# A change to a kernel

A Trainium2 kernel in Tile. Each change is traced through the code before it is run; then its result is given, and at the end why.

## The inputs

From the reference program:

~~~python
kernel_name = 'mk_cond_resid_d1_seqx_r4_d36b50'
def setup_inputs(seed: int=0):
    np.random.seed(seed)
    _w = jnp.asarray
    def _rec_inputs():
        import jax
        import jax.numpy as jnp
        _rk = jax.random.key(seed)
        x = -0.0005207 + 1.001 * jax.random.normal(jax.random.fold_in(_rk, 1), (8, 512, 256), jnp.float32)
        _lenS = 512 - jax.random.randint(jax.random.fold_in(_rk, 7), (8,), 0, max(1, 512 // 4) + 1, jnp.int32)
        _lenS2 = 512 - jax.random.randint(jax.random.fold_in(_rk, 8), (8,), 0, max(1, 512 // 4) + 1, jnp.int32)
        fside_Bx8_0 = jax.random.uniform(jax.random.fold_in(_rk, 11), (8, 8), jnp.float32, 0.0, 0.556406)
        condB_sharedgateprob = jax.random.uniform(jax.random.fold_in(_rk, 12), (8,), jnp.float32, 0.0, 0.794948)
        return (x, fside_Bx8_0, condB_sharedgateprob)
    x, fside_Bx8_0, condB_sharedgateprob = _rec_inputs()
    def _L0_cond_setup():
        import jax, jax.numpy as jnp
        import numpy as np
        E, B, S, D, F = (8, 2, 256, 256, 1024)
        key = jax.random.key(seed)
        ks = jax.random.split(key, 9)
        sc_d = 1.0 / np.sqrt(D)
        sc_f = 1.0 / np.sqrt(F)
        hidden_states = jax.random.normal(ks[0], (B, S, D), dtype=jnp.float32)
        gating_probs = jax.nn.softmax(jax.random.normal(ks[1], (B, E), dtype=jnp.float32), axis=-1)
        shared_gate_prob = jax.nn.sigmoid(jax.random.normal(ks[2], (B, 1), dtype=jnp.float32))
        Wg = jax.random.normal(ks[3], (E, D, F), dtype=jnp.float32) * sc_d
        Wu = jax.random.normal(ks[4], (E, D, F), dtype=jnp.float32) * sc_d
        Wd = jax.random.normal(ks[5], (E, F, D), dtype=jnp.float32) * sc_f
        Sg = jax.random.normal(ks[6], (D, F), dtype=jnp.float32) * sc_d
        Su = jax.random.normal(ks[7], (D, F), dtype=jnp.float32) * sc_d
        Sd = jax.random.normal(ks[8], (F, D), dtype=jnp.float32) * sc_f
        return {'hidden_states': hidden_states, 'gating_probs': gating_probs, 'shared_gate_prob': shared_gate_prob, 'Wg': Wg, 'Wu': Wu, 'Wd': Wd, 'Sg': Sg, 'Su': Su, 'Sd': Sd}
    _L0_cond_all = _L0_cond_setup()
    _L0_cond_in = {k: v for k, v in _L0_cond_all.items() if k in ('Wg', 'Wu', 'Wd', 'Sg', 'Su', 'Sd')}
    del _L0_cond_all
    return {'x': x, 'fside_Bx8_0': fside_Bx8_0, 'condB_sharedgateprob': condB_sharedgateprob, 'L0_cond_Wg': _L0_cond_in['Wg'], 'L0_cond_Wu': _L0_cond_in['Wu'], 'L0_cond_Wd': _L0_cond_in['Wd'], 'L0_cond_Sg': _L0_cond_in['Sg'], 'L0_cond_Su': _L0_cond_in['Su'], 'L0_cond_Sd': _L0_cond_in['Sd']}
~~~

## The kernel

This version passes the check below. Parts that the changes do not touch are left out, as marked.

~~~python
# ... lines 1 to 5 stand in the diff
from concourse.bass import ts
from concourse.masks import make_identity
from concourse._compat import with_exitstack
F32 = mybir.dt.float32
# ... lines 10 to 15 stand in the diff
    tc: tile.TileContext,
    x: bass.AP,
    gates: bass.AP,
    shared_gate: bass.AP,
    Wg: bass.AP,
    Wu: bass.AP,
    Wd: bass.AP,
    Sg: bass.AP,
    Su: bass.AP,
    Sd: bass.AP,
# ... lines 26 to 32 stand in the diff
    HF = S // 2
# ... lines 34 to 39 stand in the diff
    def cof(r, s):
        return CI[r] + 0.5 * s
    def pick(t, a, b=None):
        if b is None:
            return t[:, a : a + 1]
        step = b - a
# ... lines 46 to 52 stand in the diff
    hpool = pool("h", 6)
    apool = pool("ap", 1)
    spool = pool("s", 3)
    dpool = pool("d", 3)
    xxpool = pool("xx", 3)
    vpool = pool("V", 2)
# ... lines 59 to 74 stand in the diff
            gt.rearrange("p b e -> p (b e)"),
            gates.rearrange("b e -> (b e)").partition_broadcast(P),
        )
        ac.dma_start(sgt, shared_gate.partition_broadcast(P))
    def make_coef():
        rest = const.tile([P, B], F32, name="rest")
        gp.tensor_scalar(rest, sgt, -1.0, 1.0, ALU.mult, ALU.add)
        for e in range(E):
            gp.tensor_tensor(coef[:, e, :], gt[:, :, e], rest, ALU.mult)
        gp.tensor_copy(coef[:, E, :], sgt)
    def weights(e):
        return (Wg[e], Wu[e], Wd[e]) if e < E else (Sg, Su, Sd)
    class Unit:
        pass
    units = []
    for h in range(NH):
        for e in range(NE):
            u = Unit()
            u.n, u.h, u.e = len(units), h, e
            u.opens, u.closes = e == 0, e == NE - 1
            u.name = f"{h}_{e}"
            u.x, u.hub, u.rows, u.cols, u.h_, u.X, u.Ud, u.Wd, u.V = {}, {}, {}, {}, {}, {}, {}, {}, {}
            u.chain = {}
# ... lines 98 to 115 stand in the diff
        sp.dma_start(rawd[:, i], w[i])
    def make_ad(u, i):
        c = CI[i]
        a, A = rawd[:, i, :, 0], rawd[:, i, :, 1]
        if c == 0.0:
            return
        if c not in (1.0, -1.0):
            tmp = fpool.tile([P, 2, P], F32, tag="tmp", name=f"ad{u.name}_{i}", bufs=1)
            ac.mul(tmp, a, c)
            a, c = tmp, 1.0
        gp.tensor_tensor(A, A, a, ALU.add if c == 1.0 else ALU.subtract)
    def d_forms(u, key):
        i, j = SPS[key]
        d = CI[i] - CI[j]
        U = dpool.tile([P, 2, P], F32, tag="ud", name=f"ud{u.name}_{key}")
        W = dpool.tile([P, 2, 2, P], F32, tag="wd", name=f"wd{u.name}_{key}")
        gp.tensor_tensor(U, rawd[:, i, :, 1], rawd[:, j, :, 1], ALU.subtract)
        a = [rawd[:, n, :, 0] for n in (i, j)]
        if d != 1.0:
            for n in range(2):
                ac.mul(W[:, n], a[n], d)
                a[n] = W[:, n]
        gp.tensor_tensor(W[:, 0], U, a[0], ALU.subtract)
        gp.tensor_tensor(W[:, 1], a[1], U, ALU.subtract)
        u.Ud[key], u.Wd[key] = U, W
    class Batch:
        def __init__(self, u, name):
            self.u, self.name = u, name
            key, kind = name[:-1], name[-1]
            self.key, self.kind = key, kind
            if kind == "s":
                r = int(key)
                self.pairs = (((r, 1), (r, 0)),)
            else:
                i, j = SPS[key]
                self.ij = i, j
                if kind == "a":
                    self.pairs = (((i, 0), (j, 0)), ((i, 1), (j, 1)))
                else:
                    self.pairs = (((i, 1), (j, 0)), ((i, 0), (j, 1)))
# ... lines 156 to 172 stand in the diff
                    ac.mul(W, a, b.d[0])
                    a = W
            else:
                for k in range(2):
                    ac.mul(W[:, k], a[:, k], b.d[k])
                a = W
            if n == 0:
                gp.tensor_tensor(W, b.U, a, ALU.subtract)
            else:
                gp.tensor_tensor(W, a, b.U, ALU.subtract)
    def half(t, s):
        return t[:, s * HF : (s + 1) * HF]
    def x_forms(b, v, bb, xt):
        if b.kind == "a":
            (i, _), (j, _) = b.pairs[0]
            ve.tensor_sub(v, xt[i][:, 0], xt[j][:, 0])
            if b.d[0] != 1.0:
                ac.mul(v, v, 1.0 / b.d[0])
            ve.tensor_add(bb[:, 0], v, xt[j][:, 1])
            gp.tensor_tensor(bb[:, 1], v, xt[i][:, 1], ALU.add)
            return
        for n in range(b.n):
            (i, si), (j, sj) = b.pairs[n]
            ve.tensor_sub(half(v, n), half(xt[i][:, 0], si), half(xt[j][:, 0], sj))
            if b.d[n] != 1.0:
                ac.mul(half(v, n), half(v, n), 1.0 / b.d[n])
            ve.tensor_add(half(bb[:, 0], n), half(v, n), half(xt[j][:, 1], sj))
            gp.tensor_tensor(half(bb[:, 1], n), half(v, n), half(xt[i][:, 1], si), ALU.add)
    def x_v(b):
        b.v = fpool.tile([P, S], F32, tag="v", name=f"v{b.full}")
        if (b.u.h, b.name) in xs:
            sp.dma_start(b.v[:, : b.n * HF], xs[b.u.h, b.name][:, 0])
    def x_b(b):
        b.b = fpool.tile([P, 2, S], F32, tag="b", name=f"b{b.full}")
        at = b.u.h, b.name
        if at in xs:
            sp.dma_start(b.b[:, :, : b.n * HF], xs[at][:, 1:3])
        else:
            x_forms(b, b.v, b.b, {r: xhub[0, r] for r in range(NI) if (0, r) in xhub})
            to = xs[at] = dram.tile([P, 3, b.n * HF], F32, tag=f"xs{at[0]}_{at[1]}", name=f"xs{at[0]}_{at[1]}")
            sp.dma_start(to[:, 0], b.v[:, : b.n * HF])
            sp.dma_start(to[:, 1:3], b.b[:, :, : b.n * HF])
    def new_bank(m, name):
        return ps_g.tile([P, S], F32, tag=f"g{m}", name=name)
    def two(t):
        return t.rearrange("p (s c) -> p s c", s=2)
    def cells(t, b, m, which):
        return t[:, :, which[0]] if b.kind == "s" else pick(t[:, m], *which)
    def seed(b, m):
        if b.kind == "s" and m == 0:
            return
        bank = b.bank1[m] = new_bank(m, f"c1_{b.full}_{m}")
        ac.copy(two(bank), cells(Pt, b, m, b.J))
        ve.tensor_sub(two(bank), two(bank), cells(Pt, b, m, b.I))
    def products(b, bank, w, rhs, m):
        for n in range(2):
            one = (w[:, 0, n], half(rhs, 0)) if b.kind == "s" else (w[:, n, m], half(rhs, n))
            pe.matmul(half(bank, n), *one, start=False, stop=True, skip_group_check=True)
    def R1(b, m):
        products(b, b.bank1[1 if b.kind == "s" else m], b.U, b.v, m)
    def open_other(b, m):
        if b.kind == "s" and m == 0:
            return
        bank = b.bank1[m]
        other = b.other[m] = new_bank(0 if b.kind == "s" else m, f"c0_{b.full}_{m}")
        ve.tensor_sub(two(other), cells(Dt, b, m, b.J), two(bank))
    def silu(b, key, at):
        b.sg[key] = spool.tile([P, S], F32, tag="sg", name=f"sg{b.full}{key}")
        ac.activation(b.sg[key][:, : at.shape[-1]], at, AF.Silu)
    def feature(b, key, to, up, row):
        u = b.u
        one = b.kind == "s"
        ve.scalar_tensor_tensor(
            to, half(b.sg[key], 0) if one else two(b.sg[key]),
            coef[:, u.e, NI * u.h + row : NI * u.h + row + 1],
            up if one else two(up), ALU.mult, ALU.mult,
        )
    def R2(b, m, n):
        u = b.u
        k = 1 if b.kind == "s" else m
        bank = b.bank1[k] if n else b.other[k]
        products(b, bank, b.W[:, n], b.b[:, n], m)
        if n == 1:
            ve.tensor_add(two(bank), two(bank), cells(Dt, b, m, b.I))
        if b.kind == "s":
            row = int(b.key)
            silu(b, n, half(bank, 0))
            feature(b, n, sums[:, u.rows[row], 2 - n], half(bank, 1), row)
# ... lines 261 to 264 left out
        if (b.key, n) not in u.h_:
            u.h_[b.key, n] = hpool.tile([P, 4, HF], F32, tag="h", name=f"h{n}_{b.full}")
        slots = (0, 3) if b.kind == "a" else (2, 1) if n == 0 else (1, 2)
        feature(b, n, pick(u.h_[b.key, n], *slots), bank, b.ij[1 - n])
        if n == 1 and b.kind == "b":
            jobs.extend((u, what, G[0] + DELAY[b.key], job) for what, job in make_sums(u, b.key))
    class Hub:
        def __init__(self, u, r):
            self.u, self.r = u, r
            self.bank, self.sg = {}, {}
            self.full = f"{u.name}_{r}"
            self.kind, self.n = "h", 2
    def x_hub(hub):
        at = hub.u.h, hub.r
        if hub.u.n > 1:
            xhub[at] = xpool.tile([P, 2, S], F32, tag="x", name=f"x{hub.full}")
            sp.dma_start(xhub[at], xd[at])
        hub.x = xhub[at]
    def P_step(hub, m):
        r = hub.r
# ... lines 285 to 291 stand in the diff
    def Q_step(hub, m):
# ... lines 293 to 299 stand in the diff
            silu(hub, "d", bank)
        else:
            u.rows[r] = free_sums.pop(0)
            feature(hub, "d", pick(sums[:, u.rows[r]], 0, 3), bank, r)
        ac.copy(Dt[:, m, 2 * r : 2 * r + 2], two(bank))
    acc = {}
    jobs = []
    def tile_of(key):
        acc[key] = apool.tile([P, S], F32, tag=f"acc{key[0]}{key[1]}", name=f"acc{key[0]}{key[1]}_{key[2]}")
        return acc[key]
    def put(key, bank, s):
        if key not in acc:
            if s == 1.0:
                ac.copy(tile_of(key), bank)
            else:
                ac.mul(tile_of(key), bank, s)
        elif s == 1.0:
            ve.tensor_add(acc[key], bank, acc[key])
        elif s == -1.0:
            ve.tensor_sub(acc[key], acc[key], bank)
        else:
            ve.scalar_tensor_tensor(acc[key], bank, s, acc[key], ALU.mult, ALU.add)
    def flush(u, n):
        while any(job[0] is u and n in job[1] for job in jobs):
            jobs.pop(0)[-1]()
    def make_X(u, key):
        for g in range(2):
            X = u.X[key, g] = xxpool.tile([P, 2, HF], F32, tag="xx", name=f"X{key}{g}_{u.name}")
            ve.tensor_sub(X, group(u.h_[key, 1], g), group(u.h_[key, 0], g))
    vd = {}
    def v_tile(u, key):
        v = vpool.tile([P, S], F32, tag="V", name=f"V{key}_{u.name}")
        if not u.opens:
            sp.dma_start(v, vd[key])
        return v
    def add_V(u, key, v, bank):
        if u.closes:
            return ve.tensor_add(bank, bank, v)
        if u.opens:
# ... lines 339 to 346 stand in the diff
    BY_DMA = ("12", "13", "23")
    def make_sums(u, key):
        i, j = SPS[key]
        h0, h1 = u.h_[key, 0], u.h_[key, 1]
        if key in BY_DMA:
            def both(n, l, t):
                gp.dma_start(
                    pick(sums, n, l), t.unsqueeze(1).to_broadcast([P, 2, 4, HF]), accum_op=ALU.add
                )
            for (n, l, t) in ((i, j, h0), (j, i, h1)):
                yield (("p", n), ("q", l)), partial(both, u.rows[n], u.cols[l], t)
            return
        todo = [("q", j, h0), ("q", i, h1), ("p", i, h0), ("p", j, h1)]
        todo.sort(key=lambda job: (job[1], job[0] == "p"))
        for what, n, t in todo:
            if what == "p":
                to = at = u.rows[n]
            elif n in u.cols:
                to = at = u.cols[n]
            else:
                to, at = free_sums.pop(0), u.rows[n]
                u.cols[n] = to
            yield ((what, n),), partial(add, sums[:, to], sums[:, at], t)
    def group(t, g):
        return t[:, 2 * g : 2 * g + 2]
    def d_stage(u, what, key, k):
        if what in "rts":
            i, j = SPS[key]
            d = CI[i] - CI[j]
            if what == "r":
                u.chain[key] = ps_o.tile([P, S], F32, tag=f"po{k}", name=f"ch{key}_{u.name}")
# ... lines 378 to 390 left out
            if what == "r":
                put(("B", j, u.h), bank, 1.0)
                make_X(u, key)
                u.V[key] = v_tile(u, key)
            elif what == "t":
                put(("B", i, u.h), bank, -1.0)
            else:
                add_V(u, key, u.V[key], bank)
            if what == "s" and u.closes:
                put(("b", i, u.h), bank, 1.0 / d)
                put(("b", j, u.h), bank, -1.0 / d)
                put(("B", i, u.h), bank, 1.0)
                done.add((u.h, key))
        else:
            i = key
            flush(u, (what, i))
            bank = ps_o.tile([P, S], F32, tag=f"po{k}", name=f"{what}{i}_{u.name}")
            name = ("b" if what == "p" else "B"), i, u.h
            full = name in acc and what == "p"
            if full:
                ac.copy(bank, acc[name])
            at = u.rows[i] if what == "p" else u.cols[i]
            for g in range(2):
                pe.matmul(
                    two(bank), rawd[:, i, g, 0 if what == "p" else 1], group(sums[:, at], g),
# ... lines 416 to 419 left out
            if full:
                ac.copy(acc[name], bank)
            else:
                put(name, bank, 1.0)
            free_sums.append(at)
            if u.closes:
                done.add((u.h, what, i))
        if u.closes:
            for n in range(NI):
                need = {(u.h, "p", n), (u.h, "q", n)} | {(u.h, k) for k, v in SPS.items() if n in v}
                if need <= done and (u.h, n) not in closed:
                    closed.add((u.h, n))
                    close_row(u.h, n)
        yield
    done, closed = set(), set()
    def residual(u, r):
        xt = u.hubs[r].x
        b, Bt = acc["b", r, u.h], acc["B", r, u.h]
        ve.tensor_add(b, b, xt[:, 0])
        if CI[r] != 0.0:
            ve.scalar_tensor_tensor(Bt, xt[:, 0], CI[r], Bt, ALU.mult, ALU.add)
        for s in range(2):
            c = cof(r, s)
            if c != 0.0:
                ve.scalar_tensor_tensor(half(b, s), half(xt[:, 1], s), c, half(b, s), ALU.mult, ALU.add)
            ve.scalar_tensor_tensor(
# ... lines 446 to 477 left out
    def turn_rows(r):
        xt = xhub[0, r] = xpool.tile([P, 2, S], F32, tag="x", name=f"x0_{r}")
        for k in (1, 0):
            pt = ps_o.tile([P, S], F32, tag=f"po{k}", name=f"pt{r}_{k}")
            at = pt.rearrange("d (l t h) -> d t h l", l=4, h=32)
# ... lines 483 to 487 left out
            for s in range(2):
# ... lines 489 to 491 left out
                else:
                    ve.scalar_tensor_tensor(
                        half(xt[:, 0], s), half(xt[:, 1], s), -c, half(pt, s), ALU.mult, ALU.add
                    )
        xd[0, r] = dram.tile([P, 2, S], F32, tag=f"xd0_{r}", name=f"xd0_{r}")
        sp.dma_start(xd[0, r], xt)
    BATCHES = [k + c for k in SPS for c in "ab"] + [f"{r}s" for r in range(NI)]
    def prepare(h):
        for r in range(NI):
            to = xd[h, r] = dram.tile([P, 2, S], F32, tag=f"xd{h}_{r}", name=f"xd{h}_{r}")
            rows = xpool.tile([P, 2, S], F32, tag="x", name=f"xin{h}_{r}")
            at = x[NI * h + r].rearrange("(c r t) d -> r t c d", r=32, t=NT)
            for k in (1, 0):
                for q in range(4):
                    sp.dma_start(
                        rows[ts(q, 32), k].rearrange("r (t c d) -> r t c d", t=NT, d=32),
                        at[:, :, :, ts(4 * k + q, 32)],
# ... lines 509 to 511 left out
            both = xpool.tile([P, 2, S], F32, tag="x", name=f"xt{h}_{r}")
            ve.transpose(both[:, 1], rows[:, 1])
            yield
            ve.transpose(both[:, 0], rows[:, 0])
            for s in range(2):
                c = cof(r, s)
                if c != 0.0:
                    y = half(both[:, 0], s)
                    ve.scalar_tensor_tensor(y, half(both[:, 1], s), -c, y, ALU.mult, ALU.add)
            yield
            sp.dma_start(to, both)
            yield
        for name in BATCHES:
            b = Batch(units[NE * h], name)
            to = dram.tile([P, 3, b.n * HF], F32, tag=f"xs{h}_{name}", name=f"xs{h}_{name}")
            at = {}
            for n in sorted({p[0] for q in b.pairs for p in q}):
                at[n] = xpool.tile([P, 2, S], F32, tag="x", name=f"xf{h}_{name}_{n}")
                sp.dma_start(at[n], xd[h, n])
            yield
            yield
            for n in range(b.n):
                (i, si), (j, sj) = b.pairs[n]
                v = half(at[j][:, 0], sj)
                b0, b1 = half(at[j][:, 1], sj), half(at[i][:, 1], si)
                ve.tensor_sub(v, half(at[i][:, 0], si), v)
                ac.mul(v, v, 1.0 / b.d[n])
                ve.tensor_add(b0, b0, v)
                ve.tensor_add(b1, b1, v)
                for k, t in enumerate((v, b0, b1)):
                    sp.dma_start(half(to[:, k], n), t)
# ... lines 543 to 545 left out
    def touch_banks():
        zero = const.tile([P, P], mybir.dt.bfloat16, name="zero")
        ve.memset(zero, 0.0)
        warm = const.tile([P, 1], F32, name="warm")
        ac.activation(warm, ident[:, 0:1], AF.Silu)
        for pl, tag, n in ((ps_g, "g0", 3), (ps_g, "g1", 3), (ps_o, "po0", 1), (ps_o, "po1", 1)):
            for k in range(n):
                bank = pl.tile([P, S], F32, tag=tag, name=f"touch{tag}{k}")
                pe.matmul(
                    bank.rearrange("p (n f) -> p n f", f=P), zero,
                    zero.unsqueeze(1).to_broadcast([P, S // P, P]), start=True, stop=True,
                )
    SEQ = "01a 01b h2 02a 2s 02b 12a h3 12b 3s 03a 03b 13a h0' 13b 0s' 23a h1' 23b 1s'".split()
    items = []
    def item(u, what):
        if what[0] == "h":
            hub = Hub(u, int(what[1]))
            u.hubs[hub.r] = hub
            items.append(hub)
        else:
            items.append(Batch(u, what))
    for u in units:
        u.hubs = {}
    for what in ("h0", "0s", "h1", "1s"):
        item(units[0], what)
    for u in units:
        u.first = len(items)
        for what in SEQ:
            if what[-1] == "'":
                if u.n + 1 < len(units):
                    item(units[u.n + 1], what[:-1])
            else:
                item(u, what)
    EVEN = "r23' t23' s23' r01 t01 s01 r02 t02 s02 r03 t03 s03 q0".split()
    ODD = "p1' q1' p2' q2' p3' q3' r12 t12 s12 p0 r13 t13 s13".split()
    PERIOD = 100.0
    stages = []
    for u in units + [None]:
        n = len(units) if u is None else u.n
        for k in range(26):
            what = (EVEN, ODD)[k % 2][k // 2]
            v = n - 1 if what[-1] == "'" else n
            if 0 <= v < len(units) and (u is not None or what[-1] == "'"):
                stages.append((n, k, units[v], what[0], what[1:].rstrip("'")))
    base = {}
    G = [0]
# ... lines 592 to 599 stand in the diff
    LEAD = 2
    def d_events(n, k, u, what, key):
        if what == "r":
            i, j = SPS[key]
            if key == "01":
                load = (0, 1)
            else:
                load = {"02": (2,), "03": (3,)}.get(key, ())
            for i in load:
                make_ad(u, i)
            d_forms(u, key)
    dpos = [0]
    lpos = [0]
    def run_d(limit):
        while True:
            if not running:
                if not queue or queue[0][0] not in base or place(queue[0][0], queue[0][1], 0) > limit:
                    return
                n, k, u, what, key = queue.pop(0)
                running.append((d_stage(u, what, key, k % 2), n, k))
                next(running[0][0])
                continue
            gen, n, k = running[0]
            if place(n, k, 1) > limit:
                return
            next(gen)
            running.pop()
    AHEAD = {"01": 4}
    def ahead_d(limit):
        while lpos[0] < len(stages):
            n, k, u, what, key = stages[lpos[0]]
            if n not in base or place(n, k, 0) - AHEAD.get(key, 8) > limit:
# ... lines 632 to 635 left out
    for u in units:
        for i, k in ((0, 0), (1, 4), (2, 8), (3, 12)):
            loads.append((u.n, k, u, i))
    cpos = [0]
    def load_ahead(limit):
        while cpos[0] < len(loads):
            n, k, u, i = loads[cpos[0]]
            if n not in base or place(n, k, 0) > limit:
                return
            load_d(u, i)
            cpos[0] += 1
    prep = [None, 0]
    next_job = [0]
    TURN_AT = {0: 1, 4: 2, 5: 3}
    def tick():
# ... lines 651 to 656 stand in the diff
            jobs.pop(0)[-1]()
            next_job[0] = g + 1.5
        if prep[0] is not None and g >= prep[1]:
            next(prep[0], None)
            prep[1] = g + 6
    def begin(k):
        it = items[k]
        for u in units:
            if u.first == k:
                base[u.n] = G[0]
                if u.n == 1:
# ... lines 668 to 689 stand in the diff
        it = items[k]
        if it.kind == "h":
            P_step(it, m)
        elif it.kind != "s" or m == 1:
            R1(it, m)
        else:
            return
        tick()
    def seeded(b, m):
        if b is not None and b.kind != "h":
            seed(b, m)
    def opened(b, m):
        if b is not None and b.kind != "h":
            open_other(b, m)
    load_raw(units[0], 0)
    load_gates()
    touch_banks()
    for r in range(NI):
# ... lines 708 to 713 stand in the diff
    x_hub(items[0])
    u_form(items[1])
    w_form(items[1])
    x_v(items[1])
    for m in range(2):
        P_step(items[0], m)
    for k, it in enumerate(items):
        begin(k)
        nxt, then = (items[k + n] if k + n < len(items) else None for n in (1, 2))
        if it.kind == "h":
            for m in range(2):
                Q_step(it, m)
                tick()
                if k == 0 and m == 0:
                    seeded(nxt, 1)
                pre(k + 1, m)
                opened(nxt, m)
# ... lines 731 to 733 left out
        else:
            one = it.kind == "s"
            for m in range(2):
                pre(k + 1, m)
                if nxt is not None and nxt.kind == "s":
                    opened(nxt, m)
                if one:
                    opened(nxt, m)
                    R2(it, 1, m)
                    seeded(then, m)
                    tick()
                    continue
                R2(it, m, 0)
                seeded(then, m)
                tick()
                R2(it, m, 1)
                if nxt is not None and nxt.kind != "s":
                    opened(nxt, m)
                tick()
    base[len(units)] = G[0]
# ... lines 754 to 760 stand in the diff
    "condB_sharedgateprob",
    "L0_cond_Wg",
    "L0_cond_Wu",
    "L0_cond_Wd",
    "L0_cond_Sg",
    "L0_cond_Su",
    "L0_cond_Sd",
]
_OUTS = [((8, 512, 256), "float32")]
def kernel(**inputs):
    import numpy as _np
    import concourse.bacc as _bacc
    import concourse.tile as _tile
    from concourse import mybir as _mybir
    from concourse.bass_utils import run_bass_kernel_spmd as _run
    nc = _bacc.Bacc("TRN2", target_bir_lowering=False, num_devices=1)
    arrays, args = {}, []
    for name in _INS:
        a = _np.ascontiguousarray(inputs[name])
        arrays[f"in_{name}_dram"] = a
        args.append(nc.dram_tensor(f"in_{name}_dram", a.shape, _mybir.dt.from_np(a.dtype), kind="ExternalInput").ap())
    for i, (shape, dtype) in enumerate(_OUTS):
        dt = _mybir.dt.from_np(_np.dtype(dtype))
        args.append(nc.dram_tensor(f"out_{i}_dram", shape, dt, kind="ExternalOutput").ap())
    with _tile.TileContext(nc) as tc:
        kernel_body(tc, *args)
    r = _run(nc, [arrays], core_ids=[0])
    got = tuple(r.results[0][f"out_{i}_dram"] for i in range(len(_OUTS)))
    return got[0]
~~~

## The check

Each version is built for the chip and then run in the instruction-level simulator with its race detector on. The run must end, and the outputs must be finite and agree with the reference within bounds. A version can fail by a data race, a semaphore race, a deadlock, NaN or inf, wrong values, a read of memory that it has not written, or a refusal by the build. The simulator fills memory that was never written with NaN and refuses most reads of bytes that still belong to an earlier tile. Tile gives a tile its slot at its first write; tiles of one tag take their slots in the order in which the code first writes them, while other ready work may be reordered; a deadlock over slots is found when the kernel is built. The race detector takes semaphore waits and drains, with what follows from them, as order. Queue order serves between TensorE's matmuls and transposes, except in the row-tile case below; on another engine it does not order a compute instruction's write after an earlier compute instruction's read, whatever the distance. It also counts as data races, when nothing orders them, two engines on one PSUM bank and 32-partition quadrant, reads included; two matmuls from different row tiles of one tiling mode into one bank and quadrant; and two Pool instructions in which different Q7 cores both read or both write the same 16 partitions, the cores being counted from each operand's start partition. A wait on an engine's compute instruction covers its earlier compute instructions. Most reads of SBUF or PSUM bytes last written under another tensor's name are refused, padding included.

## Change 1, to the kernel above

~~~diff
--- before.py
+++ after.py
@@ -1,5 +1,8 @@
+import bisect
+import re
 from contextlib import ExitStack
 from functools import partial
+import numpy as np
 import concourse.bass as bass
 import concourse.tile as tile
 from concourse import mybir
@@ -10,6 +13,304 @@
 AF = mybir.ActivationFunctionType
 ALU = mybir.AluOpType
 PSUM = bass.MemoryType.PSUM
+class Buf:
+    def __init__(self, plan, pool, shape, dtype, name, tag=None, bufs=None, psum=False):
+        self.plan, self.pool, self.args = plan, pool, (shape, dtype)
+        self.kw = {"name": name, **({"tag": tag} if tag else {}), **({"bufs": bufs} if bufs else {})}
+        self.psum, self.name = psum, name
+        self.ring = None
+        if tag is not None and bufs:
+            self.ring = plan.rings.setdefault((id(pool), tag), Ring(bufs))
+        self.last, self.readers, self.ops = {}, {}, []
+        self.number = None
+        self.tile = None
+        n = 1
+        for k in shape[1:]:
+            n *= k
+        if psum:
+            at = np.zeros(n, np.int32)
+        else:
+            at = np.arange(n, dtype=np.int32) // 128
+        parts = 1 if psum else 4
+        at = at[None] + np.arange(parts, dtype=np.int32)[:, None] * (n // 128 + 1)
+        self.shadow = at.reshape([parts, *shape[1:]])
+    def real(self):
+        if self.tile is None:
+            self.tile = self.pool.tile(*self.args, **self.kw)
+        return self.tile
+class Ring:
+    def __init__(self, bufs):
+        self.bufs, self.tiles = bufs, []
+        self.next, self.free = 0, [0.0] * bufs
+class View:
+    def __init__(self, buf, shadow, steps):
+        self.buf, self.shadow, self.steps = buf, shadow, steps
+        self._cells = None
+    @property
+    def shape(self):
+        return (128, *self.shadow.shape[1:])
+    def __getitem__(self, at):
+        at = at if isinstance(at, tuple) else (at,)
+        at = tuple(slice(x.start, x.start + x.size) if isinstance(x, bass.DynSlice) else x for x in at)
+        first = at[0]
+        parts = self.buf.shadow.shape[0]
+        if first != slice(None):
+            first = slice(0, 1) if parts == 1 else slice(first.start // 32, -(-first.stop // 32))
+        return View(self.buf, self.shadow[(first, *at[1:])], [*self.steps, ("__getitem__", (at,), {})])
+    def _later(self, what, a, kw):
+        v = View(self.buf, self.shadow, [*self.steps, (what, a, kw)])
+        v._cells = self.cells()
+        return v
+    def rearrange(self, *a, **kw):
+        v = self._later("rearrange", a, kw)
+        left, right = (re.findall(r"\([^)]*\)|\w+", side) for side in a[0].split("->"))
+        names, sizes = [], []
+        for item, n in zip(left, self.shape):
+            parts = item.strip("()").split()
+            known = [kw.get(p) for p in parts]
+            rest = n
+            for x in known:
+                rest //= x or 1
+            names += parts
+            sizes += [rest if x is None else x for x in known]
+        sizes[0] = self.shadow.shape[0]
+        shadow = self.shadow.reshape(sizes)
+        if not any("(" in item for item in right):
+            v.shadow = shadow.transpose([names.index(n) for n in right])
+            v._cells = None
+        return v
+    def unsqueeze(self, *a):
+        return self._later("unsqueeze", a, {})
+    def to_broadcast(self, *a):
+        return self._later("to_broadcast", a, {})
+    def size(self):
+        n = 1
+        for k in self.shadow.shape[1:]:
+            n *= k
+        return n
+    def run(self):
+        n = 1
+        for k, step in zip(self.shadow.shape[:0:-1], self.shadow.strides[:0:-1]):
+            if step != 4 * n:
+                break
+            n *= k
+        return 4 * n
+    def cells(self):
+        if self._cells is None:
+            self._cells = np.unique(self.shadow).tolist()
+        return self._cells
+    def real(self):
+        t = self.buf.real()
+        for what, a, kw in self.steps:
+            t = getattr(t, what)(*a, **kw)
+        return t
+class Op:
+    __slots__ = (
+        "n", "engine", "took", "hold", "call", "before", "after", "tiles", "bufs", "lock", "left",
+        "ready", "slack", "start", "end", "work", "soon",
+    )
+class Plan:
+    AFTER = {"DVE": 35.0, "ACT": 35.0, "POOL": 80.0, "PE": 55.0, "SP": 30.0}
+    def __init__(self):
+        self.ops, self.rings = [], {}
+    def pool(self, pool, psum=False, bufs=1):
+        return PlannedPool(self, pool, psum, bufs)
+    def add(self, engine, took, hold, call, writes, reads, lock=False, work=None):
+        op = Op()
+        op.n, op.engine, op.took, op.hold, op.call = len(self.ops), engine, took, hold, call
+        op.before, op.after, op.tiles, op.bufs, op.lock, op.work = set(), [], [], set(), lock, work
+        for v, write in [(v, True) for v in writes] + [(v, False) for v in reads]:
+            buf = v.buf
+            op.bufs.add(buf)
+            if buf.number is None and buf.ring is not None:
+                ring = buf.ring
+                buf.number = len(ring.tiles)
+                ring.tiles.append(buf)
+            for c in v.cells():
+                last = buf.last.get(c)
+                if last is not None:
+                    op.before.add(last)
+                if write:
+                    op.before.update(buf.readers.get(c, ()))
+        for v in reads:
+            for c in v.cells():
+                v.buf.readers.setdefault(c, []).append(op)
+        for v in writes:
+            for c in v.cells():
+                v.buf.last[c] = op
+                v.buf.readers[c] = []
+        op.before.discard(op)
+        for buf in op.bufs:
+            buf.ops.append(op)
+        for b in op.before:
+            b.after.append(op)
+        op.tiles = [buf for buf in op.bufs if buf.ring is not None]
+        self.ops.append(op)
+        return op
+    def slacks(self):
+        t = 0.0
+        for op in self.ops:
+            if op.engine == "PE":
+                op.slack = t
+                t += op.hold
+            else:
+                op.slack = None
+        end = t + 20000.0
+        later = {}
+        for ring in self.rings.values():
+            for k in range(ring.bufs, len(ring.tiles)):
+                first = ring.tiles[k].ops[0]
+                for op in ring.tiles[k - ring.bufs].ops:
+                    if op is not first:
+                        later.setdefault(op.n, []).append(first)
+        for op in reversed(self.ops):
+            s = end if op.slack is None else op.slack
+            for nxt in op.after + later.get(op.n, []):
+                if nxt.n > op.n:
+                    s = min(s, nxt.slack - op.took - self.AFTER[nxt.engine])
+            op.slack = s
+    def order(self):
+        self.slacks()
+        engines = ("PE", "DVE", "ACT", "POOL", "SP")
+        free = dict.fromkeys(engines, 0.0)
+        waiting = {e: [] for e in engines}
+        accessed = {}
+        for op in self.ops:
+            op.left = len(op.before)
+            op.ready = 0.0
+            if not op.left:
+                waiting[op.engine].append(op)
+        for ring in self.rings.values():
+            for buf in ring.tiles:
+                accessed[buf] = len(buf.ops)
+        lock_free, lock_by = 0.0, None
+        rings = {True: 0.0, False: 0.0}
+        heavy = []
+        done = []
+        while len(done) < len(self.ops):
+            best = None
+            for e in engines:
+                found = None
+                could = []
+                for op in waiting[e]:
+                    t = max(op.ready, free[e])
+                    new = [buf for buf in op.tiles if buf.number >= buf.ring.next]
+                    if any(buf.number > buf.ring.next or not buf.ring.free for buf in new):
+                        continue
+                    t = max([t, *(buf.ring.free[0] for buf in new)])
+                    wait = op.lock and lock_by != e and lock_free > t
+                    could.append((lock_free if wait else t, wait, op))
+                if could:
+                    first = min(c[0] for c in could)
+                    found = min(
+                        (c for c in could if c[0] <= first + (1300.0 if c[1] else 1.0)),
+                        key=lambda c: (c[2].slack + 2 * (c[0] - first), c[2].n),
+                    )
+                if found is not None and (best is None or found[0] < best[0]):
+                    best = found
+            if best is None:
+                raise ValueError("the plan is stuck")
+            t, _, op = best
+            e = op.engine
+            waiting[e].remove(op)
+            op.start = t
+            for buf in op.tiles:
+                if buf.number == buf.ring.next:
+                    buf.ring.free.pop(0)
+                    buf.ring.next += 1
+            free[e] = t + op.hold
+            if op.work is not None:
+                own = op.work[1]
+                begin = max(t + (1000.0 if not own else 2200.0), rings[own])
+                if own:
+                    fin = begin + op.work[0] / 0.72
+                    heavy.append((begin, fin))
+                    del heavy[:-8]
+                    op.end = fin + 1500.0
+                else:
+                    left, at = op.work[0], begin
+                    for a, b in heavy:
+                        if b <= at or left <= 0:
+                            continue
+                        if at < a:
+                            d = min(left, a - at)
+                            left, at = left - d, at + d
+                        if left > 0:
+                            d = min(left, (b - at) * op.work[2])
+                            left, at = left - d, at + d / op.work[2]
+                    fin = at + left
+                    op.end = fin + 900.0
+                rings[own] = fin
+            else:
+                op.end = t + op.took
+            if op.lock:
+                lock_free, lock_by = t + op.hold, e
+            done.append(op)
+            for buf in op.bufs:
+                if buf in accessed:
+                    accessed[buf] -= 1
+                    if not accessed[buf]:
+                        bisect.insort(buf.ring.free, max(o.end for o in buf.ops) + 40.0)
+            for nxt in op.after:
+                nxt.left -= 1
+                if nxt.engine == e and op.work is None:
+                    at = t + op.hold if e == "PE" else op.end
+                else:
+                    at = op.end + self.AFTER[nxt.engine]
+                nxt.ready = max(nxt.ready, at)
+                if not nxt.left:
+                    waiting[nxt.engine].append(nxt)
+        return done
+class PlannedPool:
+    def __init__(self, plan, pool, psum, bufs):
+        self.plan, self.pool, self.psum, self.bufs = plan, pool, psum, bufs
+    def tile(self, shape, dtype, name, tag=None, bufs=None):
+        n = bufs or self.bufs
+        buf = Buf(self.plan, self.pool, list(shape), dtype, name, tag, n if tag else None, self.psum)
+        return View(buf, buf.shadow, [])
+class Engine:
+    PSUM = {"DVE": (160.0, 1.03, 83.0), "ACT": (164.0, 0.836, 94.0)}
+    SBUF = {"DVE": (141.0, 1.043, 83.0), "ACT": (191.0, 0.848, 94.0), "POOL": (186.0, 2.12, 44.0)}
+    def __init__(self, plan, name, real):
+        self._plan, self._name, self._real = plan, name, real
+    def __getattr__(self, what):
+        def called(*a, **kw):
+            views = [x for x in (*a, *kw.values()) if isinstance(x, View)]
+            out = a[0]
+            writes = [out] if isinstance(out, View) else []
+            reads = [v for v in views if v is not out]
+            def call():
+                r = [x.real() if isinstance(x, View) else x for x in a]
+                k = {n: x.real() if isinstance(x, View) else x for n, x in kw.items()}
+                return getattr(self._real, what)(*r, **k)
+            return self._note(what, call, out, writes, reads, kw)
+        return called
+    def _note(self, what, call, out, writes, reads, kw):
+        e = self._name
+        if what == "dma_start":
+            v = writes[0] if writes else reads[0]
+            run = min([kw.pop("run", 4096), *(x.run() for x in (*writes, *reads))])
+            size = v.size() * 512 * v.shadow.shape[0] / v.buf.shadow.shape[0]
+            run = max(32, min(4096, run))
+            one = {4096: 159.0, 2048: 84.0, 1024: 46.0, 512: 27.0}.get(run, max(9.0, run * 0.042))
+            heavy = "accum_op" in kw
+            if heavy:
+                one *= 2.06
+            work = size / run / 16 * one
+            hold = 1190.0 if e == "POOL" else 320.0 if run >= 1024 else 580.0
+            share = one / (one + 328.0)
+            return self._plan.add(e, 2500.0 + work, hold, call, writes, reads, False, (work, e == "POOL", share))
+        n = out.size()
+        if e == "PE":
+            if what == "transpose":
+                return self._plan.add(e, 275.0, 110.0, call, writes, reads)
+            n = 1.6667 * n
+            return self._plan.add(e, n + 165.0, n + 5.0, call, writes, reads)
+        psum = any(v.buf.psum for v in (*writes, *reads))
+        a, b, c = self.PSUM[e] if psum else self.SBUF[e]
+        took = a + b * n
+        lock = not psum and what not in ("transpose", "memset") and (e == "POOL" or len(reads) > 1)
+        return self._plan.add(e, took, took - c, call, writes, reads, lock)
 @with_exitstack
 def kernel_body(
     ctx: ExitStack,
@@ -26,7 +327,13 @@
     out: bass.AP,
 ):
     nc = tc.nc
-    gp, ve, ac, pe, sp = nc.gpsimd, nc.vector, nc.scalar, nc.tensor, nc.sync
+    plan = Plan()
+    gp, ve, ac, pe, sp = (
+        Engine(plan, name, real)
+        for name, real in (
+            ("POOL", nc.gpsimd), ("DVE", nc.vector), ("ACT", nc.scalar), ("PE", nc.tensor), ("SP", nc.sync)
+        )
+    )
     B, S, D = x.shape
     E, _, F = Wg.shape
     P = 128
@@ -34,6 +341,7 @@
     NT = S // P
     NE = E + 1
     NI = 4
+    NR = 5
     NH = B // NI
     CI = (0.0, 1.0, -1.0, 2.0)
     SPS = {"01": (1, 0), "02": (0, 2), "12": (1, 2), "03": (3, 0), "13": (3, 1), "23": (3, 2)}
@@ -46,7 +354,8 @@
         stop = b + (1 if step > 0 else -1)
         return t[:, a : (None if stop < 0 else stop) : step]
     def pool(name, bufs=1, **kw):
-        return ctx.enter_context(tc.tile_pool(name=name, bufs=bufs, **kw))
+        made = ctx.enter_context(tc.tile_pool(name=name, bufs=bufs, **kw))
+        return PlannedPool(plan, made, kw.get("space") == PSUM, bufs)
     const = pool("const")
     xpool = pool("x", 4)
     fpool = pool("f", 2)
@@ -59,16 +368,16 @@
     dram = pool("dram", 1, space=bass.MemoryType.DRAM)
     ps_g = pool("ps_g", 3, space=PSUM)
     ps_o = pool("ps_o", 1, space=PSUM)
-    ident = const.tile([P, P], F32, name="ident")
-    make_identity(nc, ident)
-    raw = const.tile([P, 8, 2, 2, P], F32, name="raw")
+    raw = const.tile([P, 2 * NR, 2, 2, P], F32, name="raw")
     rawd = const.tile([P, NI, 2, 2, P], F32, name="rawd")
     Pt = const.tile([P, 2, 8, HF], F32, name="Pt")
     Dt = const.tile([P, 2, 8, HF], F32, name="Dt")
     NCH = 9
     sums = const.tile([P, NCH, 4, HF], F32, name="sums")
+    ident = Dt[:, 1, 7, :P]
+    plan.add("POOL", 2000.0, 2000.0, lambda: make_identity(nc, ident.real()), [ident], [])
     coef = const.tile([P, NE, B], F32, name="coef")
-    gt = const.tile([P, B, E], F32, name="gt")
+    gt = Dt[:, 1, 6, : B * E].rearrange("p (b e) -> p b e", e=E)
     sgt = const.tile([P, B], F32, name="sgt")
     def load_gates():
         ac.dma_start(
@@ -98,18 +407,20 @@
             units.append(u)
     free_sums = list(range(NCH))
     xd, xs, xhub = {}, {}, {}
+    def slot(u, r, s=0):
+        return 2 * ((NI * u.n + r) % NR) + s
     def load_raw(u, r):
         for m in range(2):
             w = weights(u.e)[m].rearrange("(k p) (s r f) -> r s p k f", p=P, s=2, f=P)
             for s in range(2):
-                sp.dma_start(raw[:, 2 * r + s, m], w[r, s])
+                sp.dma_start(raw[:, slot(u, r, s), m], w[r, s])
     def make_at(u, r):
         tmp = fpool.tile([P, 2, 2, P], F32, tag="tmp", name=f"at{u.name}_{r}", bufs=1)
         for s in range(2):
             if cof(r, s) != 0.0:
-                ac.mul(tmp[:, s], raw[:, 2 * r + s, :, 0], cof(r, s))
+                ac.mul(tmp[:, s], raw[:, slot(u, r, s), :, 0], cof(r, s))
         s0 = 0 if cof(r, 0) != 0.0 else 1
-        A = raw[:, 2 * r + s0 : 2 * r + 2, :, 1]
+        A = raw[:, slot(u, r, s0) : slot(u, r, 2), :, 1]
         gp.tensor_tensor(A, A, tmp[:, s0:], ALU.add)
     def load_d(u, i):
         w = weights(u.e)[2].rearrange("(g i p) (o f) -> i p g o f", p=P, g=2, o=2)
@@ -156,17 +467,19 @@
             self.n = len(self.pairs)
             self.I = [2 * p[0][0] + p[0][1] for p in self.pairs]
             self.J = [2 * p[1][0] + p[1][1] for p in self.pairs]
+            self.rI = [slot(u, *p[0]) for p in self.pairs]
+            self.rJ = [slot(u, *p[1]) for p in self.pairs]
             self.d = [cof(*p[0]) - cof(*p[1]) for p in self.pairs]
             self.bank1, self.other, self.sg = {}, {}, {}
             self.full = f"{u.name}_{name}"
     def u_form(b):
         b.U = fpool.tile([P, 2, 2, P], F32, tag="u", name=f"u{b.full}")[:, : b.n]
         gp.tensor_tensor(
-            b.U, pick(raw, *b.I)[:, :, :, 1], pick(raw, *b.J)[:, :, :, 1], ALU.subtract
+            b.U, pick(raw, *b.rI)[:, :, :, 1], pick(raw, *b.rJ)[:, :, :, 1], ALU.subtract
         )
     def w_form(b):
         b.W = fpool.tile([P, 2, 2, 2, P], F32, tag="w", name=f"w{b.full}", bufs=3)
-        for n, what in enumerate((b.I, b.J)):
+        for n, what in enumerate((b.rI, b.rJ)):
             a, W = pick(raw, *what)[:, :, :, 0], b.W[:, n, : b.n]
             if b.d[0] == b.d[-1]:
                 if b.d[0] != 1.0:
@@ -285,7 +598,7 @@
         bank = hub.bank[m] = new_bank(m, f"cd_{hub.full}_{m}")
         for s in range(2):
             pe.matmul(
-                half(bank, s), raw[:, 2 * r + s, m, 0], half(hub.x[:, 0], s),
+                half(bank, s), raw[:, slot(hub.u, r, s), m, 0], half(hub.x[:, 0], s),
                 start=s == 0, stop=True, skip_group_check=True,
             )
         ac.copy(Pt[:, m, 2 * r : 2 * r + 2], two(bank))
@@ -293,7 +606,7 @@
         u, r, bank = hub.u, hub.r, hub.bank[m]
         for s in range(2):
             pe.matmul(
-                half(bank, s), raw[:, 2 * r + s, m, 1], half(hub.x[:, 1], s),
+                half(bank, s), raw[:, slot(u, r, s), m, 1], half(hub.x[:, 1], s),
                 start=False, stop=True, skip_group_check=True,
             )
         if m == 0:
@@ -339,8 +652,13 @@
             ac.copy(v, bank)
         else:
             ve.tensor_add(v, v, bank)
-        vd[key] = dram.tile([P, S], F32, tag=f"V{key}_{u.n % 2}", name=f"Vd{key}_{u.name}")
-        sp.dma_start(vd[key], v)
+        late.append((G[0] + 5, key, u, v))
+    late = []
+    def store_V(limit):
+        while late and late[0][0] <= limit:
+            _, key, u, v = late.pop(0)
+            vd[key] = dram.tile([P, S], F32, tag=f"V{key}_{u.n % 2}", name=f"Vd{key}_{u.name}")
+            sp.dma_start(vd[key], v)
     def add(to, a, b):
         gp.tensor_tensor(to, a, b, ALU.add)
     DELAY = {"01": 7, "02": 7, "12": 4, "03": 4, "13": 4, "23": 4}
@@ -592,8 +910,6 @@
     queue = []
     for n, k, u, what, key in stages:
         queue.append((n, k, u, what, key if what in "rts" else int(key)))
-    by_hand = ExitStack()
-    by_hand.enter_context(tc.manual_schedule(engines={mybir.EngineType.PE, mybir.EngineType.Pool}))
     running = []
     def place(n, k, half_):
         return base[n] + PERIOD / 26 * k + PERIOD / 52 * half_
@@ -651,6 +967,7 @@
         G[0] += 1
         g = G[0]
         load_ahead(g)
+        store_V(g)
         ahead_d(g)
         run_d(g)
         if jobs and g >= max(next_job[0], jobs[0][2]):
@@ -668,22 +985,23 @@
                     prep[0] = prepare(1)
         if k in TURN_AT:
             turn_rows(TURN_AT[k])
+        if k + 1 < len(items) and items[k + 1].kind == "h":
+            make_at(items[k + 1].u, items[k + 1].r)
         if k + 2 < len(items):
             nxt = items[k + 2]
             if nxt.kind == "h":
-                make_at(nxt.u, nxt.r)
                 x_hub(nxt)
             else:
                 u_form(nxt)
                 w_form(nxt)
                 x_v(nxt)
-                for key, r in (("03b", 0), ("13b", 1), ("23b", 2), ("23b", 3)):
-                    if nxt.name == key and nxt.u.n + 1 < len(units):
-                        load_raw(units[nxt.u.n + 1], r)
         if k + 1 < len(items):
             nxt = items[k + 1]
             if nxt.kind != "h":
                 x_b(nxt)
+                for key, n, r in (("03b", 1, 1), ("13b", 1, 2), ("23b", 1, 3), ("23b", 2, 0)):
+                    if nxt.name == key and nxt.u.n + n < len(units):
+                        load_raw(units[nxt.u.n + n], r)
     def pre(k, m):
         if k >= len(items):
             return
@@ -708,6 +1026,7 @@
         load_rows(r)
         if r:
             load_raw(units[0], r)
+    load_raw(units[1], 0)
     make_coef()
     turn_rows(0)
     make_at(units[0], 0)
@@ -754,7 +1073,10 @@
     end = G[0]
     while queue or running:
         tick()
-    by_hand.close()
+    T = mybir.EngineType
+    with tc.manual_schedule(engines={T.PE, T.Pool, T.DVE, T.Activation, T.SP}):
+        for op in plan.order():
+            op.call()
 _INS = [
     "x",
     "fside_Bx8_0",
~~~

### Trace

1. Hunks in order.
 - Imports, plus new classes `Buf`, `Ring`, `View`, `Op`, `Plan`, `PlannedPool`, `Engine`. They record ops, order them, and call them later.
 - The engines `gp, ve, ac, pe, sp` become recorders.
 - `NR = 5`. `pool` returns a `PlannedPool`.
 - `raw` grows from 8 to 2*NR = 10 slots. `ident` becomes `Dt[:, 1, 7, :P]` and `gt` becomes `Dt[:, 1, 6, :64]`.
 - The V store is delayed through `late` and `store_V`.
 - `by_hand` is removed.
 - `make_at` moves from distance 2 to distance 1, and the `load_raw` triggers move. A first `load_raw(units[1], 0)` is added.
 - At the end, all five engines are emitted in plan order.

2. Space, in bytes per partition.
 - Const: raw 20480, rawd 8192, Pt 16384, Dt 16384, sums 36864, coef 288, sgt 32, rest 32, zero 256, warm 32. Total 98944.
 - x: 4*4096 = 16384. f: tmp 2048, v 4096, b 8192, u 4096, w 12288, total 30720. h: 24576. acc: 8*2048 = 16384. s: 6144. d: 3072 + 6144 = 9216. xx: 6144. V: 4096.
 - The sum is 98944+16384+30720+24576+16384+6144+9216+6144+4096 = 212608. The Trainium skill gives 224 KiB less 16 KiB of scratch, so about 208 KiB, about 212,800 usable.
 - It fits with about 200 bytes left. A separate `ident` (512) and `gt` (256) would not fit, which explains the aliasing. A tile under a new tag in the left-out lines would break this, but those lines also stood in the earlier version.

3. Slots of `raw`. `slot` is 2*((4n+r)%5)+s.
 - Unit 0 takes groups 0,1,2,3. Unit 1 takes 4,0,1,2. Unit 2 takes 3,4,0,1.
 - At `x_b(03b)` of unit n, row 1 of unit n+1 loads into (4n+5)%5, which is row 0's group. Are there later reads of row 0? Its batches are 0s, 01, 02, 03. `u_form` and `w_form` of 03b ran one `begin` earlier, at distance 2. None remain.
 - At 13b, row 2 of n+1 goes to (4n+6)%5, row 1's group. 13b is row 1's last batch, already formed.
 - At 23b, row 3 of n+1 goes to row 2's group, and row 0 of n+2 goes to (4n+8)%5 = (4n+3)%5, row 3's group. Both were last used by 23b.
 - Row 0 of unit 1 goes to group 4, free at the start. The last guard is `nxt.u.n + n < len(units)`. This closes.

4. Are rows loaded before use? h0' follows 13a, and its row came a unit earlier. h1' comes after 23a, while row 1 was loaded at 03b. h2 comes in the next unit, after 13b. h3 comes after 23b. All are loaded earlier in recorded order.

5. `pick(raw, *b.rI)`. Kind a gives slots 2g, 2g+1, step 1. Kind b gives 2g+1, 2g, step -1, with stop 2g-1, which becomes `None` at g = 0. `make_at` slices `slot(u, r, s0) : slot(u, r, 2)`, at most 8:10. Legal.

6. Does the later `make_at` miss a reader of the summed weight? For h2 then 02a, `begin` with k+1 = h2 runs `make_at` first and `u_form(02a)` afterwards. For h1 and 1s, `begin(1)` does the same. h0 has the explicit `make_at(units[0], 0)`. `P_step` reads only form 0, which `make_at` does not change. `Q_step` of a hub comes after the previous item's `begin`. Closed.

7. Aliases in `Dt`.
 - `Dt[:, 1, 6:8]` is first overwritten by `Q_step` of h3, m = 1. Items are h0,0s,h1,1s,01a(4),01b(5),h2(6),02a,2s,02b,12a,h3(11).
 - The printed users of `ident` are `warm` and the row turns; the last is `TURN_AT[5]`, at item 5. `gt` is read in `make_coef`, before the items.
 - Cells are 128 elements wide: ident is element 3840, cell 30; gt is 3584, cell 28. h3's `ac.copy` therefore depends on every recorded reader.
 - No batch reads row 3 of Dt before h3, and the copy writes all 512 elements. Storage keeps one tensor name.
 - The body of `close_row` is left out. If it used `ident`, the values would be wrong. The printed `prepare` turns its rows with `ve.transpose`, but that does not settle the output path.

8. Do recorded dependencies cover true ones?
 - `add` takes the last writer for each cell, and for writes the readers too. An operand that is both output and input is skipped in `reads`, but its write entry still adds the last writer. Two views of one bank make the op its own reader, cleared by the write.
 - An accumulating DMA writes `sums` and depends on the last writer.
 - PSUM shadows are one cell per bank, so seed, matmuls, copies and the next matmul stay in order whenever one writes.
 - Two readers of one bank may swap. Emission still goes through Tile, which serializes two engines on one bank.

9. View arithmetic.
 - `"p (b e) -> p b e", e=8` on (128,64) gives [4,8,8].
 - `gt.rearrange("p b e -> p (b e)")` keeps the precomputed cells.
 - `"d (l t h) -> d t h l", l=4, h=32` gives [1,4,4,32] before the transpose.
 - `rows[ts(q, 32), k]` selects part q, then sizes[0] = 1.
 - `at.shape[-1]` in `silu` gives 256 or 512. Fine.

10. Can the plan or Tile deadlock?
 - An op may open a tile only if its number equals `ring.next` and `ring.free` is nonempty. A slot enters `free` only after all ops of its tile were emitted. Emitted order thus respects slot reuse in every ring, and manual order on five engines follows one topological order.
 - `the plan is stuck` needs recorded order itself to overdraw a ring. The changed one is V, with 2 slots. At 3.85 ticks per stage, s02 ends near tick 64 and its store is at 69; the third tile (r03) first loads near 72. s12 stores near 73 and r13 opens near 83. s03 stores near 92 and r23' opens near 102. s01 stores near 46 and r12 opens near 52. It holds.

11. `store_V` versus the next unit. `vd[key]` is read at the next unit's r stage, about 85 ticks later, while the store comes 5 ticks later. The last unit of each half returns early. DRAM tag `V{key}_{n % 2}` is reused two units on, after the read of n+1. Closed.

12. `touch_banks`. The written-bits of each bank that takes a seed must be set, because seeds rely on `start=False`. Touch tiles are numbers 0..2 in each g ring, so no real bank can precede them. Which slot Tile gives to each is unchanged in kind. A hub's matmul with `start=s == 0` clears the bank, and both halves set their columns again.

13. Lazily created untagged const tiles pass explicit names as before, so distinct names should give distinct slots. `make_identity` gets a 2-D [128,128] view in SBUF on Pool, legal. `kw.pop("run", ...)` happens before the deferred call.

14. Weighing. No printed line gives a fault. Remaining risks are an unseen use of `ident` in `close_row`, the margin of about 200 bytes, and a ring overdrawn in hidden parts. The riskiest new access is `ident` inside `Dt`; it is closed for the printed users by h3 at item 11 against `TURN_AT` ending at item 5. The forecast is a pass.

Verdict before the run: it passes the check (chance of passing: 79 in 100).

### Result

The version passed the check. It also gave the right result on a Trainium2 chip.

## Why change 1 passed

A near version deadlocked:

~~~text
DeadlockException: Deadlock detected!
Tile w0_0_03b_156 (needed by I-157, InstActivation from kernel.py::284) is waiting for a slot of tag 'w' of pool 'f' (bufs=3); all of that tag's slots are held by w0_0_01b_146, w0_0_02b_151, w0_0_0s_140.
Tile pt1_1_211 (needed by I-212, InstMatmult from kernel.py::284) is waiting for a slot of tag 'po1' of pool 'ps_o' (bufs=1); all of that tag's slots are held by pt0_1_180.
If the tiles on a line above must be live at the same time, raise bufs= for their tag or give some of them another tag.
  line 1106, in kernel: with _tile.TileContext(nc) as tc:
~~~

From that version to this one (the hunks that bear on the fault; one other is left out):

~~~diff
--- before.py
+++ after.py
@@ -119,13 +119,12 @@
         op = Op()
         op.n, op.engine, op.took, op.hold, op.call = len(self.ops), engine, took, hold, call
-        op.before, op.after, op.allots, op.bufs, op.lock, op.work = set(), [], [], set(), lock, work
+        op.before, op.after, op.tiles, op.bufs, op.lock, op.work = set(), [], [], set(), lock, work
         for v, write in [(v, True) for v in writes] + [(v, False) for v in reads]:
             buf = v.buf
             op.bufs.add(buf)
-            if not buf.ops and buf.ring is not None:
+            if buf.number is None and buf.ring is not None:
                 ring = buf.ring
                 buf.number = len(ring.tiles)
                 ring.tiles.append(buf)
-                op.allots.append(buf)
             for c in v.cells():
                 last = buf.last.get(c)
@@ -146,4 +145,5 @@
         for b in op.before:
             b.after.append(op)
+        op.tiles = [buf for buf in op.bufs if buf.ring is not None]
         self.ops.append(op)
         return op
@@ -195,8 +195,8 @@
                 for op in waiting[e]:
                     t = max(op.ready, free[e])
-                    if op.allots:
-                        if any(buf.ring.next != buf.number or not buf.ring.free for buf in op.allots):
-                            continue
-                        t = max(t, *(buf.ring.free[0] for buf in op.allots))
+                    new = [buf for buf in op.tiles if buf.number >= buf.ring.next]
+                    if any(buf.number > buf.ring.next or not buf.ring.free for buf in new):
+                        continue
+                    t = max([t, *(buf.ring.free[0] for buf in new)])
                     wait = op.lock and lock_by != e and lock_free > t
                     could.append((lock_free if wait else t, wait, op))
@@ -215,7 +215,8 @@
             waiting[e].remove(op)
             op.start = t
-            for buf in op.allots:
-                buf.ring.free.pop(0)
-                buf.ring.next += 1
+            for buf in op.tiles:
+                if buf.number == buf.ring.next:
+                    buf.ring.free.pop(0)
+                    buf.ring.next += 1
             free[e] = t + op.hold
             if op.work is not None:
~~~

The planned order emits all five engines by hand, so it must also respect Tile's slots. Tile gives a slot at whichever write is emitted first, and that need not be the first one recorded. One tile can have several independent writers: in `w_form`, `ac.mul(W[:, k], a[:, k], b.d[k])` writes separate parts of one `w` tile, and neither part depends on the other.

The near version put a buffer only in the `allots` of its first recorded op. Any other writer faced no ring test and could be emitted while that tile had no slot counted.

Its message fits. `w0_0_03b_156`, needed by an activation, waits while `w0_0_01b_146`, `w0_0_02b_151` and `w0_0_0s_140` hold the three slots. `pt1_1_211` waits behind `pt0_1_180` in a tag with one slot. The unguarded writer is likely a later `ac.mul` of the `w` tile; the message does not name the pair. The wait of `pt1_1_211` is likely a consequence of the first: `Buf` gives a PSUM tile one cell, so a later matmul of it already depends on the first recorded one and could not be planned ahead of it.

This version tests every op: `new = [buf for buf in op.tiles if buf.number >= buf.ring.next]`, skipped if `buf.number > buf.ring.next or not buf.ring.free`. Whichever writer comes first then takes the slot, through `if buf.number == buf.ring.next`. The rule comes from the check's text on first writes, and the message agrees with it.

The trace in hindsight. The forecast was right. Step 10 decided it: "An op may open a tile only if its number equals `ring.next`" is what the new test enforces, for any writer. It did not name the case that makes this matter, a tile with independent writers emitted out of recorded order.

Recounted: 212608 of about 212,800 bytes, about 200 left; cells 30 and 28; h3 at item 11; V stores at 46, 69, 73 and 92 before the openings at 52, 72, 83 and 102.

Step 7 left `close_row` open, and steps 2 and 14 left hidden parts open. The pass settles these for this build and input: no wrong value from a late use of `ident`, no lack of space, no stuck plan.

To carry over. When a kernel emits its instructions in a planned order over Tile pools, check that the plan's slot test covers every op that could be the first emitted on a tile, not only the first recorded one. Look for tiles whose parts are written by independent instructions.
